# A change to a kernel

A Trainium2 kernel in Tile. Each change is traced through the code before it is run; then its result is given, and at the end why.

## The inputs

From the reference program:

~~~python
kernel_name = 'mk_prb_d1_jaxref_r4_515a58'
~~~

The reference program's inputs, by name, type and shape:

~~~text
L0_attn_hidden_states: float32 [1, 2048, 512]
L0_attn_w_qkv: float32 [1536, 512]
L0_attn_w_o: float32 [512, 512]
L0_ffn_gate_W_packed: int32 [4096, 256]
L0_ffn_gate_scales: float32 [4096, 16]
L0_ffn_up_W_packed: int32 [4096, 256]
L0_ffn_up_scales: float32 [4096, 16]
L0_ffn_down_W_packed: int32 [512, 2048]
L0_ffn_down_scales: float32 [512, 128]
~~~

## The kernel

This version passes the check below.

~~~python
import math
from contextlib import ExitStack
import concourse.bass as bass
import concourse.tile as tile
from concourse import mybir
from concourse._compat import with_exitstack
from concourse.masks import make_causal_mask, make_identity
F16 = mybir.dt.float16
BF16 = mybir.dt.bfloat16
F32 = mybir.dt.float32
F32R = mybir.dt.float32r
I32 = mybir.dt.int32
AF = mybir.ActivationFunctionType
ALU = mybir.AluOpType
AX = mybir.AxisListType
PSUM = bass.MemoryType.PSUM
P = 128
S = 2048
H = 512
HEADS = 16
D = H // HEADS
NT = S // P
TB = 512
NTB = S // TB
NK = H // P
NOG = H // P
NP = HEADS // 2
FF = 4096
GN = 512
NG = FF // GN
NC = GN // P
EPS = 1e-5
MASKED = -3.0e38
GELU_A = math.sqrt(0.044715)
GELU_B = 0.7978845608028654
SPLIT = 2.0**-12
HIGH = 0xFFFFF000 - (1 << 32)
HIGH_SCALE = (1.0 + SPLIT) / 4.0
MIXED_SCALE = -0.25 / SPLIT
STEPS = NTB * (NTB + 1) * 2
@with_exitstack
def block_kernel(
    ctx: ExitStack,
    tc: tile.TileContext,
    x: bass.AP,
    w_qk: bass.AP,
    w_v: bass.AP,
    w_o: bass.AP,
    packed: bass.AP,
    scales: bass.AP,
    out: bass.AP,
):
    nc = tc.nc
    const = ctx.enter_context(tc.tile_pool(name="const", bufs=1))
    ident = const.tile([P, P], F32, tag="ident", name="ident")
    make_identity(nc, ident)
    mask_qk = const.tile([P, TB], F32, tag="mask_qk", name="mask_qk")
    nc.vector.memset(mask_qk[:, : TB - P], 0.0)
    make_causal_mask(nc, mask_qk[:, TB - P :], mask_val=MASKED)
    ident_h = const.tile([P, P], BF16, tag="ident_h", name="ident_h")
    nc.vector.tensor_copy(ident_h, ident)
    ones_h = const.tile([P, P], BF16, tag="ones_h", name="ones_h")
    nc.vector.memset(ones_h, 1.0)
    ones = const.tile([P, D], F32, tag="ones", name="ones")
    nc.vector.memset(ones, 1.0)
    late = ctx.enter_context(tc.tile_pool(name="late", bufs=1, side="right"))
    aT = [
        [late.tile([P, TB], F32, tag=f"aT{og}_{b}", name=f"aT{og}_{b}") for b in range(NTB)]
        for og in range(NOG)
    ]
    norm_stack = ExitStack()
    norm = norm_stack.enter_context(tc.tile_pool(name="norm", bufs=1, side="right"))
    xnT = [norm.tile([P, NK, TB], F32, tag=f"xnT{b}", name=f"xnT{b}") for b in range(NTB)]
    with (
        tc.manual_schedule(),
        tc.tile_pool(name="small", bufs=4) as small,
        tc.tile_pool(name="wa", bufs=2) as wa,
        tc.tile_pool(name="vals", bufs=1) as vals,
        tc.tile_pool(name="qk", bufs=8) as qkp,
        tc.tile_pool(name="tops", bufs=4) as topsp,
        tc.tile_pool(name="neg", bufs=6) as negp,
        tc.tile_pool(name="probs", bufs=4) as probs,
        tc.tile_pool(name="sums", bufs=5) as sump,
        tc.tile_pool(name="clip", bufs=2) as clipp,
        tc.tile_pool(name="ps_s", bufs=3, space=PSUM) as ps_s,
        tc.tile_pool(name="ps_t", bufs=3, space=PSUM) as ps_t,
        tc.tile_pool(name="ps_m", bufs=1, space=PSUM) as ps_m,
    ):
        turn = [0]
        def spare(dtype, name):
            i = (turn[0] + 1) % 2
            return ps_m.tile([P, TB], dtype, tag=f"m{i}", name=name)
        v = [vals.tile([P, 4, H], F32, tag=f"v{b}", name=f"v{b}") for b in range(NTB)]
        parts = [vals.tile([P, 4, P], BF16, tag=f"parts{i}", name=f"parts{i}") for i in range(4)]
        for i in range(4):
            nc.gpsimd.memset(parts[i], 0.0)
        def load_qk(og):
            w = wa.tile([P, NK, 2, P], F32, tag="wqk", name=f"wqk{og}")
            nc.sync.dma_start(out=w, in_=w_qk[og].rearrange("p (k a o) -> p k a o", k=NK, a=2))
            return w
        qT, kT = {}, {}
        def project(og, b, which):
            w = wqk[og]
            ps = spare(F32, f"ps_qk{og}_{b}_{which}")
            for k in range(NK):
                nc.tensor.matmul(
                    ps,
                    lhsT=w[:, k, which, :],
                    rhs=xnT[b][:, k, :],
                    start=(k == 0),
                    stop=(k == NK - 1),
                )
            t = qkp.tile([P, TB], F32, tag=f"qk{which}", name=f"qk{which}_{og}_{b}")
            (qT, kT)[which][og, b] = t
            if which == 0:
                nc.scalar.activation(t, ps, AF.Copy, scale=1.0 / math.sqrt(D))
            else:
                nc.scalar.copy(t, ps)
        items = [(p, qb) for p in range(NP) for qb in range(NTB)]
        units = []
        for p, qb in items:
            units += [(p, qb, i, c) for i in range(4) for c in range(qb)]
            units += [(p, qb, i, qb) for i in reversed(range(4))]
        steps = [(p, qb, kt) for p, qb in items for kt in range(4 * qb + 4)]
        left = {(p, qb): 4 * (qb + 1) for p, qb in items}
        tops, negs = {}, {}
        def rows_of(p, h):
            j = 2 * (p % 2) + h
            return slice(D * j, D * (j + 1))
        def score_rows(n):
            p, qb, i, c = units[n]
            w = TB if c < qb else (i + 1) * P
            tiles = []
            for h in range(2):
                rows = rows_of(p, h)
                ps = ps_s.tile([P, TB], F32, tag="s", name=f"ps_s{n}_{h}")
                nc.tensor.matmul(
                    ps[:, :w],
                    lhsT=qT[p // 2, qb][rows, i * P : (i + 1) * P],
                    rhs=kT[p // 2, c][rows, :w],
                    start=True,
                    stop=True,
                )
                tiles.append(ps)
            return tiles
        def maxima(n, tiles):
            p, qb, i, c = units[n]
            if (p, qb) not in tops:
                tops[p, qb] = topsp.tile([P, 4, 2, NTB], F32, tag="tops", name=f"tops{p}_{qb}")
            w = TB if c < qb else (i + 1) * P
            for h, ps in enumerate(tiles):
                top = tops[p, qb][:, i, h, c : c + 1]
                if c == qb:
                    nc.vector.tensor_tensor_reduce(
                        ps[:, :w], ps[:, :w], mask_qk[:, TB - w :], 1.0, MASKED,
                        ALU.add, ALU.max, top,
                    )
                else:
                    nc.vector.tensor_reduce(top, ps[:, :w], AX.X, ALU.max)
            left[p, qb] -= 1
            if left[p, qb] == 0:
                split(n, p, qb)
        due = []
        def split(n, p, qb):
            negm = negp.tile([P, 4, 2], F32, tag="negm", name=f"negm{p}_{qb}")
            nc.vector.tensor_reduce(
                negm, tops[p, qb][:, :, :, : qb + 1], AX.X, ALU.max, negate=True
            )
            buf = parts[2 * (p % 2) + len(negs) % 2]
            part = buf.rearrange("p i (h w) -> p i h w", h=4)[:, :, 2 * (p % 2) : 2 * (p % 2) + 2]
            copy = buf.rearrange("p i (h w) -> p i h w", h=4)[:, :, :2] if p == NP - 1 else None
            for j in range(3):
                nc.gpsimd.tensor_copy(part[:, :, :, j], negm)
                if copy is not None:
                    nc.gpsimd.tensor_copy(copy[:, :, :, j], part[:, :, :, j])
                if j < 2:
                    nc.gpsimd.tensor_tensor(negm, negm, part[:, :, :, j], ALU.subtract)
            due.append((n + 3, p, qb, buf))
        def rows_from_parts():
            _, p, qb, buf = due.pop(0)
            pt = spare(BF16, f"pm{p}_{qb}")
            for i in range(4):
                nc.tensor.transpose(pt[:, i * P : (i + 1) * P], buf[:, i, :], ident_h)
            negs[p, qb] = negp.tile([P, TB], BF16, tag="neg", name=f"neg{p}_{qb}")
            nc.scalar.copy(negs[p, qb], pt)
        def copy_last():
            for b in range(NTB):
                for t, src in ((qT, qT[NOG - 1, b]), (kT, kT[NOG - 1, b])):
                    which = "01"[t is kT]
                    t[NOG, b] = qkp.tile([P, TB], F32, tag=f"qk{which}", name=f"qk{which}c{b}")
                    nc.sync.dma_start(out=t[NOG, b][:64], in_=src[64:])
        def score_cols(n, other=False):
            p, qb, kt = steps[n]
            c0 = max(0, kt - 4 * qb) * P
            tiles = []
            pool = ps_s if other else ps_t
            for h in range(2):
                first = rows_of(0 if other else p, h).start
                rows = slice(first, first + 3)
                ps = pool.tile([P, TB], F32, tag="s" if other else "t", name=f"ps_t{n}_{h}")
                nc.tensor.matmul(
                    ps[:, c0:],
                    lhsT=ones_h[rows, :],
                    rhs=negs[p, qb][rows, c0:],
                    start=True,
                    stop=False,
                )
                tiles.append(ps)
            return tiles
        def add_scores(n, tiles, other=False):
            p, qb, kt = steps[n]
            c0 = max(0, kt - 4 * qb) * P
            og = NOG if other else p // 2
            for h, ps in enumerate(tiles):
                rows = rows_of(0 if other else p, h)
                nc.tensor.matmul(
                    ps[:, c0:],
                    lhsT=kT[og, kt // 4][rows, (kt % 4) * P : (kt % 4 + 1) * P],
                    rhs=qT[og, qb][rows, c0:],
                    start=False,
                    stop=True,
                )
        def exponentials(n, tiles):
            p, qb, kt = steps[n]
            c0 = max(0, kt - 4 * qb) * P
            prob = probs.tile([P, 2, TB], F32, tag="prob", name=f"prob{n}")
            if kt < 4 * qb:
                for h, ps in enumerate(tiles):
                    nc.scalar.activation(prob[:, h, :], ps, AF.Exp)
                return prob
            clip = clipp.tile([P, 2, P], F32, tag="clip", name=f"clip{n}")
            for h, ps in enumerate(tiles):
                nc.scalar.activation(clip[:, h], ps[:, c0 : c0 + P], AF.Relu, scale=-1.0)
                if c0 + P < TB:
                    nc.scalar.activation(prob[:, h, c0 + P :], ps[:, c0 + P :], AF.Exp)
            diag = prob[:, :, c0 : c0 + P]
            nc.scalar.activation(diag, clip, AF.Exp, scale=-1.0)
            nc.gpsimd.affine_select(
                out=diag,
                in_=diag,
                compare_op=ALU.is_ge,
                fill=0.0,
                base=0,
                pattern=[[0, 2], [1, P]],
                channel_multiplier=-1,
            )
            return prob
        avs, sums = {}, {}
        def attend(n, prob):
            p, qb, kt = steps[n]
            if kt == 0:
                turn[0] = (NTB * p + qb) % 2
                avs[p, qb] = ps_m.tile([P, TB], F32, tag=f"m{turn[0]}", name=f"av{p}_{qb}")
            av = avs[p, qb]
            c0 = max(0, kt - 4 * qb) * P
            for h in range(4):
                head = 2 * p + h % 2
                nc.tensor.matmul(
                    av[D * h : D * (h + 1), c0:],
                    lhsT=v[kt // 4][:, kt % 4, D * head : D * (head + 1)] if h < 2 else ones,
                    rhs=prob[:, h % 2, c0:],
                    start=(kt == 0),
                    stop=(kt == 4 * qb + 3),
                )
            if kt == 4 * qb + 3:
                full.append((p, qb))
        full, invert = [], []
        def keep_attention():
            p, qb = full.pop(0)
            av = avs[p, qb]
            og, half = p // 2, slice(64 * (p % 2), 64 * (p % 2 + 1))
            if p % 2 == 0:
                sums[og, qb] = sump.tile([P, TB], F32, tag="sums", name=f"sums{og}_{qb}")
            nc.scalar.copy(aT[og][qb][half], av[:64])
            nc.vector.tensor_copy(sums[og, qb][half], av[64:])
            if p % 2 == 1:
                invert.extend((og, qb, i) for i in range(4))
        def normalize_attention():
            og, qb, i = invert.pop(0)
            part = sums[og, qb][:, i * P : (i + 1) * P]
            nc.vector.reciprocal(part, part)
            dst = aT[og][qb][:, i * P : (i + 1) * P]
            nc.gpsimd.tensor_tensor(dst, dst, part, ALU.mult)
        wqk = {0: None}
        with (
            tc.tile_pool(name="x", bufs=1) as xp,
            tc.tile_pool(name="xn", bufs=2) as xnp,
        ):
            xs = []
            for t in range(NT):
                xt = xp.tile([P, H], F32, tag=f"x{t % 8}", name=f"x{t}")
                nc.sync.dma_start(out=xt, in_=x[t * P : (t + 1) * P, :])
                xs.append(xt)
                if t == 3:
                    wqk[0] = load_qk(0)
                    wv = xp.tile([P, NK, H], F32, tag="wv", name="wv")
                    nc.sync.dma_start(out=wv, in_=w_v.rearrange("p (k o) -> p k o", k=NK))
            wqk[1] = load_qk(1)
            mvs, rstds = {}, {}
            def statistics(b):
                mv = small.tile([P, 4, 2], F32, tag="mv", name=f"mv{b}")
                for i in range(4):
                    st = small.tile([P, 6], F32, tag="st", name=f"st{b}_{i}")
                    nc.vector.bn_stats(st, xs[4 * b + i])
                    nc.vector.bn_aggr(mv[:, i, :], st)
                ve = small.tile([P, 4], F32, tag="ve", name=f"ve{b}")
                nc.vector.tensor_scalar(ve, mv[:, :, 1], EPS, None, ALU.add)
                sd = small.tile([P, 4], F32, tag="sd", name=f"sd{b}")
                nc.scalar.activation(sd, ve, AF.Sqrt)
                q = small.tile([P, 4], F32, tag="q", name=f"q{b}")
                nc.vector.reciprocal(q, sd)
                nc.vector.tensor_tensor(q, q, ve, ALU.mult)
                nc.vector.tensor_tensor(q, q, sd, ALU.add)
                nc.vector.tensor_scalar(q, q, 0.5, None, ALU.mult)
                rstd = small.tile([P, 4], F32, tag="rstd", name=f"rstd{b}")
                nc.vector.reciprocal(rstd, q)
                mvs[b], rstds[b] = mv, rstd
            def normalize(b, i):
                xn = xnp.tile([P, NK, 8, 16], F32, tag="xn", name=f"xn{b}_{i}")
                nc.vector.tensor_scalar(
                    xn,
                    xs[4 * b + i].rearrange("p (b r k) -> p k r b", b=16, r=8),
                    mvs[b][:, i, 0:1],
                    rstds[b][:, i : i + 1],
                    ALU.subtract,
                    ALU.mult,
                )
                pt = ps_t.tile([P, TB], F32, tag="t", name=f"ptx{b}_{i}")
                for k in range(NK):
                    nc.tensor.transpose(
                        pt[:, k * P : (k + 1) * P], xn[:, k].rearrange("p r b -> p (r b)"), ident
                    )
                nc.scalar.copy(
                    xnT[b][:, :, i * P : (i + 1) * P],
                    pt.rearrange("p (k t) -> p k t", k=NK),
                )
            def project_values(t):
                ps = ps_m.tile([P, H], F32, tag="m0", name=f"ps_v{t}")
                for k in range(NK):
                    nc.tensor.matmul(
                        ps,
                        lhsT=xnT[t // 4][:, k, (t % 4) * P : (t % 4 + 1) * P],
                        rhs=wv[:, k, :],
                        start=(k == 0),
                        stop=(k == NK - 1),
                    )
                nc.scalar.copy(v[t // 4][:, t % 4, :], ps)
            statistics(0)
            for i in range(4):
                normalize(0, i)
            done = 0
            for b in range(NTB):
                if b + 1 < NTB:
                    statistics(b + 1)
                project(0, b, 0)
                if b + 1 < NTB:
                    normalize(b + 1, 0)
                project(0, b, 1)
                for i in range(4):
                    if i > 0 and b + 1 < NTB:
                        normalize(b + 1, i)
                    for n in range(done, done + b + 1):
                        if due and n >= due[0][0]:
                            rows_from_parts()
                        ps = score_rows(n)
                        if n == done:
                            project_values(4 * b + i)
                        maxima(n, ps)
                    done += b + 1
        pending, waiting = [], False
        last = len(steps) - STEPS
        for n, (p, qb, kt) in enumerate(steps[:last]):
            og, own = p // 2, n % (2 * STEPS)
            if due and n + STEPS >= due[0][0]:
                rows_from_parts()
            ps = score_cols(n)
            ps_max = score_rows(n + STEPS)
            add_scores(n, ps)
            if len(pending) == 2:
                attend(*pending.pop(0))
            prob = exponentials(n, ps)
            maxima(n + STEPS, ps_max)
            if waiting:
                keep_attention()
            waiting = bool(full)
            pending.append((n, prob))
            if invert and kt < 4 * qb:
                normalize_attention()
            if og + 1 < NOG and own % 4 == 0 and 4 <= own <= 32:
                project(og + 1, own // 8 if own % 8 else own // 8 - 1, (own // 4) % 2)
            if own == 36 and og + 2 < NOG:
                wqk[og + 2] = load_qk(og + 2)
            if n == last - STEPS:
                copy_last()
        while due:
            rows_from_parts()
        for n in range(last, len(steps), 2):
            two = [score_cols(n), score_cols(n + 1, other=True)]
            add_scores(n, two[0])
            add_scores(n + 1, two[1], other=True)
            for _ in range(2):
                attend(*pending.pop(0))
            for i in range(2):
                pending.append((n + i, exponentials(n + i, two[i])))
            if waiting:
                keep_attention()
            waiting = bool(full)
            if invert:
                normalize_attention()
        while pending:
            attend(*pending.pop(0))
        while full:
            keep_attention()
        while invert:
            normalize_attention()
    lmp = ctx.enter_context(tc.tile_pool(name="lm", bufs=1, reuse_waits="tile"))
    accp = ctx.enter_context(tc.tile_pool(name="acc", bufs=1, reuse_waits="tile"))
    wdp = ctx.enter_context(tc.tile_pool(name="wd", bufs=2, reuse_waits="tile"))
    stage = ctx.enter_context(tc.tile_pool(name="stage", bufs=3, reuse_waits="tile"))
    tp = ctx.enter_context(tc.tile_pool(name="deq", bufs=2, reuse_waits="tile"))
    gup = ctx.enter_context(tc.tile_pool(name="gu", bufs=4, reuse_waits="tile"))
    ps_f = ctx.enter_context(tc.tile_pool(name="ps_f", bufs=8, space=PSUM))
    def bank(name):
        return ps_f.tile([P, TB], F32, tag="f", name=name)
    W = 2 * P
    def load_words(g, m, j):
        words = packed[g].rearrange("p (m c n) -> p m c n", m=3, c=2)[:, m]
        scale = scales[g].rearrange("b (m n) -> b m n", m=3)[:, m]
        pk = stage.tile([P, W], I32, tag="pk", name=f"pk{g}_{m}_{j}")
        if m < 2:
            cols = slice(j * P, (j + 1) * P)
            nc.sync.dma_start(out=pk.rearrange("p (c n) -> p c n", c=2), in_=words[:, :, cols])
        else:
            cols = slice((j % 2) * W, (j % 2 + 1) * W)
            nc.sync.dma_start(out=pk, in_=words[:, j // 2, cols])
        n = cols.stop - cols.start
        sc = stage.tile([P, W], F32, tag="sc", name=f"sc{g}_{m}_{j}")
        for r in range(8):
            nc.sync.dma_start(out=sc[16 * r : 16 * (r + 1), :n], in_=scale[:, cols])
        return pk, sc
    gu, wd = {}, {}
    def piece(g, m, j, staged):
        key = f"{g}_{m}_{j}"
        pk, sc = staged
        code = tp.tile([P, W], I32, tag="code", name=f"code{key}")
        nc.vector.tensor_scalar(code, pk, 0xFF, None, ALU.bitwise_and)
        yield 0.29
        spread = tp.tile([P, W], I32, tag="spread", name=f"spread{key}")
        nc.vector.scalar_tensor_tensor(
            spread, code, 12, code, ALU.logical_shift_left, ALU.bitwise_or
        )
        yield 0.43
        y = tp.tile([P, W], I32, tag="code", name=f"y{key}")
        nc.vector.tensor_scalar(
            y, spread, 9, 0x0E000E00, ALU.logical_shift_left, ALU.bitwise_and
        )
        yield 0.29
        nc.vector.tensor_scalar(y, y, 0x40004000, None, ALU.bitwise_or)
        yield 0.29
        nc.vector.tensor_scalar(
            spread, spread, 12, 0x80008000 - (1 << 32), ALU.logical_shift_left, ALU.bitwise_and
        )
        yield 0.29
        y16 = y.bitcast(F16)
        mag = tp.tile([P, W], I32, tag="mag", name=f"mag{key}")
        mag16 = mag.bitcast(F16)
        nc.vector.tensor_scalar(mag16, y16, 4.0, -4.0, ALU.min, ALU.add)
        yield 0.29
        nc.vector.tensor_tensor(mag16, mag16, y16, ALU.add)
        yield 0.43
        nc.vector.tensor_tensor(mag, mag, spread, ALU.bitwise_or)
        if m == 2:
            cols = slice((j % 2) * W, (j % 2 + 1) * W)
            for nib in range(2):
                c = 2 * (j // 2) + nib
                if (g, c) not in wd:
                    wd[g, c] = wdp.tile([P, H], F32, tag=f"wd{nib}", name=f"wd{g}_{c}")
                codes = mag16.rearrange("p (n nib) -> p nib n", nib=2)[:, nib]
                nc.gpsimd.tensor_tensor(wd[g, c][:, cols], codes, sc, ALU.mult)
            yield 0.43
            return
        w = tp.tile([P, NK, P], F32, tag="w", name=f"w{key}")
        for c in range(2):
            nc.gpsimd.tensor_tensor(
                w[:, 2 * c : 2 * c + 2],
                mag16.rearrange("p (c n nib) -> p c nib n", c=2, nib=2)[:, c],
                sc[:, :P].unsqueeze(1).to_broadcast([P, 2, P]),
                ALU.mult,
            )
        yield 0.43
        yield None
        parts = gup.tile([P, 3, NK, P], F32R, tag="gu", name=f"gu{key}")
        high = tp.tile([P, NK, P], F32, tag="high", name=f"high{key}")
        nc.vector.tensor_scalar(high.bitcast(I32), w.bitcast(I32), HIGH, None, ALU.bitwise_and)
        nc.gpsimd.tensor_tensor(parts[:, 1], w, high, ALU.subtract)
        nc.scalar.activation(parts[:, 2], high, AF.Copy, scale=SPLIT)
        nc.scalar.copy(parts[:, 0], high)
        nc.gpsimd.tensor_tensor(
            parts[:, 2], parts[:, 2].bitcast(F32), parts[:, 1].bitcast(F32), ALU.subtract
        )
        gu[g, m, j] = parts
        yield 0.43
    pieces = [(0, 0, 0), (0, 1, 0), (0, 2, 0)]
    for g in range(NG):
        for j in range(0, NC, 2):
            pieces += [(g, 0, j + 1), (g, 1, j + 1), (g, 2, j + 1)]
            h, i = (g, j + 2) if j + 2 < NC else (g + 1, 0)
            if h < NG:
                pieces += [(h, 0, i), (h, 1, i), (h, 2, i)]
    staged = []
    def fetch():
        if pieces:
            staged.append((pieces[0], load_words(*pieces.pop(0))))
    def weights():
        rest, made = None, 0
        while True:
            if made < limit[0]:
                key, words = staged.pop(0)
                ops = piece(*key, words)
                for i, cost in enumerate(ops):
                    if cost is None:
                        break
                    yield cost
                    if i == 3 and rest is not None:
                        yield from rest
                        rest = None
                fetch()
                made += 1
                if key[1] < 2:
                    rest = ops
            else:
                if rest is not None:
                    yield from rest
                    rest = None
                yield None
    work = weights()
    budget, limit = [0.0], [3]
    def advance(us):
        budget[0] = min(budget[0] + us, us + 0.3)
        while budget[0] > 0:
            cost = next(work)
            if cost is None:
                return
            budget[0] -= cost
    def need(made):
        while not made():
            assert next(work) is not None
    lm = [lmp.tile([P, 2, NK, TB], F32R, tag=f"lm{b}", name=f"lm{b}") for b in range(NTB)]
    xh = {}
    def end(rest):
        if rest is not None:
            for _ in rest:
                pass
    def token_rest(b, k):
        x, low, mixed = xnT[b][:, k], lm[b][:, 0, k], lm[b][:, 1, k]
        high = tp.tile([P, TB], F32, tag="high", name=f"highx{b}_{k}")
        nc.vector.tensor_scalar(high.bitcast(I32), x.bitcast(I32), HIGH, None, ALU.bitwise_and)
        nc.gpsimd.tensor_tensor(low, x, high, ALU.subtract)
        yield
        nc.vector.scalar_tensor_tensor(
            mixed, high, SPLIT, low.bitcast(F32), ALU.mult, ALU.subtract
        )
        nc.scalar.activation(low, low.bitcast(F32), AF.Copy, scale=1.0 / SPLIT)
    def token_high(b, k):
        xh[b, k] = late.tile([P, TB], F32R, tag=f"aT{k}_{b}", name=f"xh{b}_{k}")
        nc.vector.scalar_tensor_tensor(
            xh[b, k], lm[b][:, 0, k].bitcast(F32), -SPLIT, xnT[b][:, k], ALU.mult, ALU.add
        )
    with tc.manual_schedule():
        wo = []
        for og in range(0, NOG, 2):
            t = gup.tile([P, 3, NK, P], F32, tag="gu", name=f"wo{og}")
            for i in range(2):
                wo.append(t[:, i].rearrange("p k o -> p (k o)"))
                nc.sync.dma_start(out=wo[og + i], in_=w_o[og + i])
        acc = [accp.tile([P, H], F32, tag=f"acc{t}", name=f"acc{t}") for t in range(NT)]
        for t in range(NT):
            nc.sync.dma_start(out=acc[t], in_=x[t * P : (t + 1) * P, :])
            if t in (1, 2, 3):
                fetch()
        tokens = None
        for t in range(NT):
            po = bank(f"po{t}")
            for og in range(NOG):
                nc.tensor.matmul(
                    po,
                    lhsT=aT[og][t // 4][:, (t % 4) * P : (t % 4 + 1) * P],
                    rhs=wo[og],
                    start=(og == 0),
                    stop=(og == NOG - 1),
                )
            nc.vector.tensor_tensor(acc[t], acc[t], po, ALU.add)
            end(tokens)
            tokens = token_rest(t // 4, t % 4)
            next(tokens)
            if t >= 4:
                token_high(t // 4 - 1, t % 4)
            if t >= 3:
                advance(0.9)
        need(lambda: (0, 0, 0) in gu and (0, 1, 0) in gu)
        end(tokens)
        for k in range(NK):
            token_high(NTB - 1, k)
        norm_stack.close()
        ip = ctx.enter_context(
            tc.tile_pool(name="inter", bufs=10, side="right", reuse_waits="tile")
        )
        ep = ctx.enter_context(tc.tile_pool(name="elem", bufs=2, side="right", reuse_waits="tile"))
        def combine(ps, dst, name):
            t = ep.tile([P, TB], F32, tag="t", name=f"t{name}")
            nc.scalar.activation(t, ps[0], AF.Copy, scale=HIGH_SCALE)
            nc.vector.scalar_tensor_tensor(dst, ps[1], MIXED_SCALE, t, ALU.mult, ALU.add)
        def products(g, m, j, b):
            ps = [bank(f"gu{g}_{m}_{j}_{b}_{i}") for i in range(2)]
            parts = gu[g, m, j]
            for k in range(NK):
                for dst, i, mov, start, stop in (
                    (ps[0], 0, xh[b, k], k == 0, False),
                    (ps[0], 1, lm[b][:, 0, k], False, k == NK - 1),
                    (ps[1], 2, lm[b][:, 1, k], k == 0, k == NK - 1),
                ):
                    nc.tensor.matmul(dst, lhsT=parts[:, i, k], rhs=mov, start=start, stop=stop)
            return ps
        inters = {}
        def gate_and_up(g, j, b):
            name = f"{g}_{j}_{b}"
            need(lambda: (g, 0, j) in gu and (g, 1, j) in gu)
            ps = products(g, 0, j, b)
            down()
            gate = ep.tile([P, TB], F32, tag="gate", name=f"gate{name}")
            combine(ps, gate, f"g{name}")
            e = ep.tile([P, TB], F32, tag="e", name=f"e{name}")
            nc.scalar.activation(e, gate, AF.Square, scale=GELU_A)
            advance(0.5)
            nc.vector.scalar_tensor_tensor(e, e, 1.0, gate, ALU.add, ALU.mult)
            nc.scalar.activation(e, e, AF.Tanh, scale=GELU_B)
            add()
            ps = products(g, 1, j, b)
            down()
            nc.vector.scalar_tensor_tensor(gate, e, 1.0, gate, ALU.add, ALU.mult)
            advance(0.8)
            inter = ip.tile([P, TB], F32, tag="inter", name=f"inter{name}")
            combine(ps, inter, f"u{name}")
            nc.vector.scalar_tensor_tensor(inter, gate, 0.5, inter, ALU.mult, ALU.mult)
            inters[g, j, b] = inter
            if j % 2 == 1:
                downs.extend((g, j, 4 * b + i) for i in range(4))
            add()
            advance(1.4)
        downs, adds = [], []
        def down():
            if not downs:
                return
            g, j, t = downs.pop(0)
            po = bank(f"pd{g}_{j}_{t}")
            for c in (j - 1, j):
                nc.tensor.matmul(
                    po,
                    lhsT=inters[g, c, t // 4][:, (t % 4) * P : (t % 4 + 1) * P],
                    rhs=wd[g, c],
                    start=(c == j - 1),
                    stop=(c == j),
                )
            adds.append((g, j, t, po))
        def add():
            if not adds:
                return
            g, j, t, po = adds.pop(0)
            nc.vector.scalar_tensor_tensor(acc[t], po, 0.25, acc[t], ALU.mult, ALU.add)
            if (g, j) == (NG - 1, NC - 1):
                nc.sync.dma_start(out=out[t * P : (t + 1) * P, :], in_=acc[t])
        for g in range(NG):
            for j in range(NC):
                for b in range(NTB):
                    limit[0] = min(3 * (NC * g + j + 2), 3 * NC * NG)
                    gate_and_up(g, j, b)
        while downs:
            down()
            add()
def _arranged(a):
    import numpy as np
    x = np.asarray(a["L0_attn_hidden_states"]).reshape(S, H)
    w = np.asarray(a["L0_attn_w_qkv"])
    w_qk = w[: 2 * H].reshape(2, NOG, P, 16, 8, 4)
    w_qk = w_qk.transpose(1, 4, 3, 5, 0, 2).reshape(NOG, P, NK * 2 * P)
    w_v = w[2 * H :].reshape(H, 16, 8, 4).transpose(2, 1, 3, 0).reshape(P, NK * H)
    w_o = np.asarray(a["L0_attn_w_o"]).T.reshape(NOG, P, H)
    def wide(w):
        w = np.asarray(w).reshape(NG, 16, 8, 4, 16, 8, 2)
        return w.transpose(0, 5, 4, 6, 3, 2, 1).reshape(NG, P, 2 * GN)
    def wide_scales(s):
        return np.asarray(s).reshape(NG, 16, 8, 4, 16).transpose(0, 4, 3, 2, 1).reshape(NG, 16, GN)
    wd = np.asarray(a["L0_ffn_down_W_packed"]).reshape(H, NG, 16, 8, 2)
    wd = wd.transpose(1, 3, 2, 4, 0).reshape(NG, P, 2 * H)
    sd = np.asarray(a["L0_ffn_down_scales"]).reshape(H, NG, 16).transpose(1, 2, 0)
    packed = np.concatenate(
        [wide(a["L0_ffn_gate_W_packed"]), wide(a["L0_ffn_up_W_packed"]), wd], axis=2
    )
    scales = np.concatenate(
        [wide_scales(a["L0_ffn_gate_scales"]), wide_scales(a["L0_ffn_up_scales"]), sd], axis=2
    )
    named = {
        "x": x, "w_qk": w_qk, "w_v": w_v, "w_o": w_o, "packed": packed, "scales": scales
    }
    return {n: np.ascontiguousarray(v) for n, v in named.items()}
def kernel(**inputs):
    import concourse.bacc as bacc
    from concourse.bass_utils import run_bass_kernel_spmd
    arrays = _arranged(inputs)
    nc = bacc.Bacc("TRN2", target_bir_lowering=False, num_devices=1, dynamic_dma_scratch_size=1024)
    args = [
        nc.dram_tensor(n, v.shape, mybir.dt.from_np(v.dtype), kind="ExternalInput").ap()
        for n, v in arrays.items()
    ]
    out = nc.dram_tensor("out", (S, H), F32, kind="ExternalOutput").ap()
    with tile.TileContext(nc) as tc:
        block_kernel(tc, *args, out)
    r = run_bass_kernel_spmd(nc, [arrays], core_ids=[0])
    return r.results[0]["out"].reshape(1, S, H)
~~~

## The check

Each version is built for the chip and then run in the instruction-level simulator with its race detector on. The run must end, and the outputs must be finite and agree with the reference within bounds. A version can fail by a data race, a semaphore race, a deadlock, NaN or inf, wrong values, a read of memory that it has not written, or a refusal by the build. The simulator fills memory that was never written with NaN and refuses most reads of bytes that still belong to an earlier tile. Tile gives a tile its slot at its first write; tiles of one tag take their slots in the order in which the code first writes them, while other ready work may be reordered; a deadlock over slots is found when the kernel is built.

## Change 1, to the kernel above

~~~diff
--- before.py
+++ after.py
@@ -76,9 +76,9 @@
         tc.tile_pool(name="small", bufs=4) as small,
         tc.tile_pool(name="wa", bufs=2) as wa,
         tc.tile_pool(name="vals", bufs=1) as vals,
-        tc.tile_pool(name="qk", bufs=8) as qkp,
-        tc.tile_pool(name="tops", bufs=4) as topsp,
-        tc.tile_pool(name="neg", bufs=6) as negp,
+        tc.tile_pool(name="qk", bufs=9) as qkp,
+        tc.tile_pool(name="tops", bufs=6) as topsp,
+        tc.tile_pool(name="neg", bufs=8) as negp,
         tc.tile_pool(name="probs", bufs=4) as probs,
         tc.tile_pool(name="sums", bufs=5) as sump,
         tc.tile_pool(name="clip", bufs=2) as clipp,
@@ -100,6 +100,9 @@
             return w
         qT, kT = {}, {}
         def project(og, b, which):
+            for _ in project_halves(og, b, which):
+                pass
+        def project_halves(og, b, which):
             w = wqk[og]
             ps = spare(F32, f"ps_qk{og}_{b}_{which}")
             for k in range(NK):
@@ -110,30 +113,34 @@
                     start=(k == 0),
                     stop=(k == NK - 1),
                 )
+                if k == 1:
+                    yield
             t = qkp.tile([P, TB], F32, tag=f"qk{which}", name=f"qk{which}_{og}_{b}")
             (qT, kT)[which][og, b] = t
             if which == 0:
                 nc.scalar.activation(t, ps, AF.Copy, scale=1.0 / math.sqrt(D))
             else:
                 nc.scalar.copy(t, ps)
-        items = [(p, qb) for p in range(NP) for qb in range(NTB)]
-        units = []
-        for p, qb in items:
-            units += [(p, qb, i, c) for i in range(4) for c in range(qb)]
-            units += [(p, qb, i, qb) for i in reversed(range(4))]
-        steps = [(p, qb, kt) for p, qb in items for kt in range(4 * qb + 4)]
-        left = {(p, qb): 4 * (qb + 1) for p, qb in items}
+            yield
+        units, steps = [], []
+        for qb in range(NTB):
+            units += [(qb, i, c) for i in range(4) for c in range(qb)]
+            units += [(qb, i, qb) for i in reversed(range(4))]
+            steps += [(qb, kt) for kt in range(4 * qb + 4)]
+        left = {(p, qb): 4 * (qb + 1) for p in range(NP) for qb in range(NTB)}
         tops, negs = {}, {}
         def rows_of(p, h):
             j = 2 * (p % 2) + h
             return slice(D * j, D * (j + 1))
-        def score_rows(n):
-            p, qb, i, c = units[n]
+        def tile_of(pool, name):
+            return pool.tile([P, TB], F32, tag="s" if pool is ps_s else "t", name=name)
+        def score_rows(p, n, pool):
+            qb, i, c = units[n]
             w = TB if c < qb else (i + 1) * P
             tiles = []
             for h in range(2):
                 rows = rows_of(p, h)
-                ps = ps_s.tile([P, TB], F32, tag="s", name=f"ps_s{n}_{h}")
+                ps = tile_of(pool, f"ps_s{p}_{n}_{h}")
                 nc.tensor.matmul(
                     ps[:, :w],
                     lhsT=qT[p // 2, qb][rows, i * P : (i + 1) * P],
@@ -143,8 +150,8 @@
                 )
                 tiles.append(ps)
             return tiles
-        def maxima(n, tiles):
-            p, qb, i, c = units[n]
+        def maxima(p, n, tiles):
+            qb, i, c = units[n]
             if (p, qb) not in tops:
                 tops[p, qb] = topsp.tile([P, 4, 2, NTB], F32, tag="tops", name=f"tops{p}_{qb}")
             w = TB if c < qb else (i + 1) * P
@@ -159,76 +166,74 @@
                     nc.vector.tensor_reduce(top, ps[:, :w], AX.X, ALU.max)
             left[p, qb] -= 1
             if left[p, qb] == 0:
-                split(n, p, qb)
-        due = []
-        def split(n, p, qb):
+                split(p, qb)
+        due, tick = [], [0]
+        def split(p, qb):
             negm = negp.tile([P, 4, 2], F32, tag="negm", name=f"negm{p}_{qb}")
             nc.vector.tensor_reduce(
                 negm, tops[p, qb][:, :, :, : qb + 1], AX.X, ALU.max, negate=True
             )
-            buf = parts[2 * (p % 2) + len(negs) % 2]
+            buf = parts[2 * (p % 2) + qb % 2]
             part = buf.rearrange("p i (h w) -> p i h w", h=4)[:, :, 2 * (p % 2) : 2 * (p % 2) + 2]
-            copy = buf.rearrange("p i (h w) -> p i h w", h=4)[:, :, :2] if p == NP - 1 else None
             for j in range(3):
                 nc.gpsimd.tensor_copy(part[:, :, :, j], negm)
-                if copy is not None:
-                    nc.gpsimd.tensor_copy(copy[:, :, :, j], part[:, :, :, j])
                 if j < 2:
                     nc.gpsimd.tensor_tensor(negm, negm, part[:, :, :, j], ALU.subtract)
-            due.append((n + 3, p, qb, buf))
+            due.append((tick[0] + 3, p, qb, buf))
         def rows_from_parts():
             _, p, qb, buf = due.pop(0)
-            pt = spare(BF16, f"pm{p}_{qb}")
+            og, half = p // 2, slice(64 * (p % 2), 64 * (p % 2 + 1))
+            if p < 2:
+                pt = ps_t.tile([P, TB], BF16, tag="t", name=f"pm{p}_{qb}")
+            else:
+                pt = spare(BF16, f"pm{p}_{qb}")
             for i in range(4):
                 nc.tensor.transpose(pt[:, i * P : (i + 1) * P], buf[:, i, :], ident_h)
-            negs[p, qb] = negp.tile([P, TB], BF16, tag="neg", name=f"neg{p}_{qb}")
-            nc.scalar.copy(negs[p, qb], pt)
-        def copy_last():
-            for b in range(NTB):
-                for t, src in ((qT, qT[NOG - 1, b]), (kT, kT[NOG - 1, b])):
-                    which = "01"[t is kT]
-                    t[NOG, b] = qkp.tile([P, TB], F32, tag=f"qk{which}", name=f"qk{which}c{b}")
-                    nc.sync.dma_start(out=t[NOG, b][:64], in_=src[64:])
-        def score_cols(n, other=False):
-            p, qb, kt = steps[n]
+            if (og, qb) not in negs:
+                negs[og, qb] = negp.tile([P, TB], BF16, tag="neg", name=f"neg{og}_{qb}")
+            nc.scalar.copy(negs[og, qb][half], pt[half])
+        def rows_when_due():
+            if due and tick[0] >= due[0][0]:
+                rows_from_parts()
+            tick[0] += 1
+        def score_cols(p, n, pool):
+            qb, kt = steps[n]
             c0 = max(0, kt - 4 * qb) * P
             tiles = []
-            pool = ps_s if other else ps_t
             for h in range(2):
-                first = rows_of(0 if other else p, h).start
+                first = rows_of(p, h).start
                 rows = slice(first, first + 3)
-                ps = pool.tile([P, TB], F32, tag="s" if other else "t", name=f"ps_t{n}_{h}")
+                ps = tile_of(pool, f"ps_t{p}_{n}_{h}")
                 nc.tensor.matmul(
                     ps[:, c0:],
                     lhsT=ones_h[rows, :],
-                    rhs=negs[p, qb][rows, c0:],
+                    rhs=negs[p // 2, qb][rows, c0:],
                     start=True,
                     stop=False,
                 )
                 tiles.append(ps)
             return tiles
-        def add_scores(n, tiles, other=False):
-            p, qb, kt = steps[n]
+        def add_scores(p, n, tiles):
+            qb, kt = steps[n]
             c0 = max(0, kt - 4 * qb) * P
-            og = NOG if other else p // 2
             for h, ps in enumerate(tiles):
-                rows = rows_of(0 if other else p, h)
+                rows = rows_of(p, h)
                 nc.tensor.matmul(
                     ps[:, c0:],
-                    lhsT=kT[og, kt // 4][rows, (kt % 4) * P : (kt % 4 + 1) * P],
-                    rhs=qT[og, qb][rows, c0:],
+                    lhsT=kT[p // 2, kt // 4][rows, (kt % 4) * P : (kt % 4 + 1) * P],
+                    rhs=qT[p // 2, qb][rows, c0:],
                     start=False,
                     stop=True,
                 )
-        def exponentials(n, tiles):
-            p, qb, kt = steps[n]
+        def exponentials(p, n, tiles):
+            qb, kt = steps[n]
             c0 = max(0, kt - 4 * qb) * P
-            prob = probs.tile([P, 2, TB], F32, tag="prob", name=f"prob{n}")
+            prob = probs.tile([P, 2, TB], F32, tag="prob", name=f"prob{p}_{n}")
             if kt < 4 * qb:
                 for h, ps in enumerate(tiles):
                     nc.scalar.activation(prob[:, h, :], ps, AF.Exp)
                 return prob
-            clip = clipp.tile([P, 2, P], F32, tag="clip", name=f"clip{n}")
+            clip = clipp.tile([P, 2, P], F32, tag="clip", name=f"clip{p}_{n}")
             for h, ps in enumerate(tiles):
                 nc.scalar.activation(clip[:, h], ps[:, c0 : c0 + P], AF.Relu, scale=-1.0)
                 if c0 + P < TB:
@@ -246,10 +251,10 @@
             )
             return prob
         avs, sums = {}, {}
-        def attend(n, prob):
-            p, qb, kt = steps[n]
+        def attend(p, n, prob):
+            qb, kt = steps[n]
             if kt == 0:
-                turn[0] = (NTB * p + qb) % 2
+                turn[0] = (NTB * p + qb) % 2 if p < NP - 2 else p % 2
                 avs[p, qb] = ps_m.tile([P, TB], F32, tag=f"m{turn[0]}", name=f"av{p}_{qb}")
             av = avs[p, qb]
             c0 = max(0, kt - 4 * qb) * P
@@ -315,6 +320,7 @@
                 rstd = small.tile([P, 4], F32, tag="rstd", name=f"rstd{b}")
                 nc.vector.reciprocal(rstd, q)
                 mvs[b], rstds[b] = mv, rstd
+            xns = {}
             def normalize(b, i):
                 xn = xnp.tile([P, NK, 8, 16], F32, tag="xn", name=f"xn{b}_{i}")
                 nc.vector.tensor_scalar(
@@ -325,7 +331,10 @@
                     ALU.subtract,
                     ALU.mult,
                 )
-                pt = ps_t.tile([P, TB], F32, tag="t", name=f"ptx{b}_{i}")
+                xns[b, i] = xn
+            def flip(b, i):
+                pt = ps_m.tile([P, TB], F32, tag=f"m{i % 2 if b == 0 else 0}", name=f"ptx{b}_{i}")
+                xn = xns.pop((b, i))
                 for k in range(NK):
                     nc.tensor.transpose(
                         pt[:, k * P : (k + 1) * P], xn[:, k].rearrange("p r b -> p (r b)"), ident
@@ -334,7 +343,7 @@
                     xnT[b][:, :, i * P : (i + 1) * P],
                     pt.rearrange("p (k t) -> p k t", k=NK),
                 )
-            def project_values(t):
+            def value_halves(t):
                 ps = ps_m.tile([P, H], F32, tag="m0", name=f"ps_v{t}")
                 for k in range(NK):
                     nc.tensor.matmul(
@@ -344,67 +353,77 @@
                         start=(k == 0),
                         stop=(k == NK - 1),
                     )
+                    if k == 1:
+                        yield
                 nc.scalar.copy(v[t // 4][:, t % 4, :], ps)
+                yield
             statistics(0)
             for i in range(4):
                 normalize(0, i)
-            done = 0
+                flip(0, i)
+            later = [(1, b, which) for b in range(NTB) for which in range(2)]
+            n = 0
             for b in range(NTB):
                 if b + 1 < NTB:
                     statistics(b + 1)
+                    normalize(b + 1, 0)
                 project(0, b, 0)
-                if b + 1 < NTB:
-                    normalize(b + 1, 0)
                 project(0, b, 1)
                 for i in range(4):
-                    if i > 0 and b + 1 < NTB:
-                        normalize(b + 1, i)
-                    for n in range(done, done + b + 1):
-                        if due and n >= due[0][0]:
-                            rows_from_parts()
-                        ps = score_rows(n)
-                        if n == done:
-                            project_values(4 * b + i)
-                        maxima(n, ps)
-                    done += b + 1
+                    if b + 1 < NTB:
+                        flip(b + 1, i)
+                    full_width = [value_halves(4 * b + i)] * 2
+                    if b >= 2:
+                        full_width += [project_halves(*later.pop(0))] * 2
+                    for j in range(b + 1):
+                        rows_when_due()
+                        tiles = [score_rows(0, n, ps_s), score_rows(1, n, ps_t)]
+                        for p in range(2):
+                            maxima(p, n, tiles[p])
+                        if j == 0 and i < 3 and b + 1 < NTB:
+                            normalize(b + 1, i + 1)
+                        n += 1
+                        for _ in range(-(-len(full_width) // (b + 1 - j))):
+                            next(full_width.pop(0))
         pending, waiting = [], False
-        last = len(steps) - STEPS
-        for n, (p, qb, kt) in enumerate(steps[:last]):
-            og, own = p // 2, n % (2 * STEPS)
-            if due and n + STEPS >= due[0][0]:
-                rows_from_parts()
-            ps = score_cols(n)
-            ps_max = score_rows(n + STEPS)
-            add_scores(n, ps)
+        for m in range((NP - 2) * STEPS):
+            p, n = divmod(m, STEPS)
+            ahead = p + 3 if p % 2 == 0 else p + 1
+            og, own = p // 2, m % (2 * STEPS)
+            rows_when_due()
+            ps = score_cols(p, n, ps_t)
+            ps_max = score_rows(ahead, n, ps_s)
+            add_scores(p, n, ps)
             if len(pending) == 2:
                 attend(*pending.pop(0))
-            prob = exponentials(n, ps)
-            maxima(n + STEPS, ps_max)
+            prob = exponentials(p, n, ps)
+            maxima(ahead, n, ps_max)
             if waiting:
                 keep_attention()
             waiting = bool(full)
-            pending.append((n, prob))
+            pending.append((p, n, prob))
+            qb, kt = steps[n]
             if invert and kt < 4 * qb:
                 normalize_attention()
-            if og + 1 < NOG and own % 4 == 0 and 4 <= own <= 32:
-                project(og + 1, own // 8 if own % 8 else own // 8 - 1, (own // 4) % 2)
-            if own == 36 and og + 2 < NOG:
+            if og > 0 and og + 1 < NOG and own in (1, 2, 6, 8, 16, 18):
+                i = (1, 2, 6, 8, 16, 18).index(own)
+                project(og + 1, i // 2 + 1, i % 2)
+            if og + 2 < NOG and own in (76, 78):
+                project(og + 2, 0, (own - 76) // 2)
+            if og + 2 < NOG and own == 20:
                 wqk[og + 2] = load_qk(og + 2)
-            if n == last - STEPS:
-                copy_last()
         while due:
             rows_from_parts()
-        for n in range(last, len(steps), 2):
-            two = [score_cols(n), score_cols(n + 1, other=True)]
-            add_scores(n, two[0])
-            add_scores(n + 1, two[1], other=True)
+        for n in range(STEPS):
+            two = [score_cols(NP - 2, n, ps_t), score_cols(NP - 1, n, ps_s)]
+            for i in range(2):
+                add_scores(NP - 2 + i, n, two[i])
             for _ in range(2):
                 attend(*pending.pop(0))
             for i in range(2):
-                pending.append((n + i, exponentials(n + i, two[i])))
-            if waiting:
+                pending.append((NP - 2 + i, n, exponentials(NP - 2 + i, n, two[i])))
+            while full:
                 keep_attention()
-            waiting = bool(full)
             if invert:
                 normalize_attention()
         while pending:
~~~

### Trace

1. The diff, hunk by hunk.
 - Pools: `qk` 8 to 9, `tops` 4 to 6, `neg` 6 to 8.
 - `project` becomes a drain of `project_halves`, which yields after k=1 and at the end (`spare` bank m0 or m1, tags qk0/qk1).
 - `units` and `steps` lose p; `score_rows`, `maxima` and others take p, and `score_rows` and `score_cols` also a pool (tags s, t).
 - `split` picks `parts[2 * (p % 2) + qb % 2]` and drops the copy; `due` runs on `tick`.
 - `negs` is keyed by (og, qb), written in halves; `copy_last` goes.
 - `attend` puts p=6,7 on banks m0 and m1.
 - `normalize` splits into `normalize` and `flip` (m0/m1); values become `value_halves` (m0).
 - The prelude scores pairs 0 and 1; the main loop runs p=0..5 with `ahead`; the last loop runs 6 and 7 together.

2. Space. The attention phase in KiB: const 3.1, late 32, norm 32, small 0.75, wa 8, vals 36, qk 18×2=36, tops 0.75, neg 8.25, probs 16, sums 10, clip 2, x/wv/xn 28, about 213. The unchanged feed-forward phase, which builds, holds const 3.1, late 32, norm 32, lm 64, acc 32, wd 8, stage 6, deq 14, gu 24, about 215. The new sum is below one that already fits. PSUM is still 3+3+2=8 banks.

3. Are all pairs scored before use? The prelude covers p=0,1. `ahead` for p=0..5 gives 3,2,5,4,7,6. STEPS is 4·5·2=40, equal to both list lengths. Each (p, qb) takes 4(qb+1) units, so `left` reaches zero at n=3, 11, 23, 39. All c ≤ qb of `tops` are written before the reduction reads `: qb + 1`.

4. Due times. At iteration n of the prelude tick is n before and n+1 after `rows_when_due`, so a split at n is due at n+4. Two entries arrive together and leave at n+4 and n+5: (0,0) at 7, (1,0) at 8. The qb3 pair from n=39 leaves at m=3 and 4; pair 0 reads it at n=24, pair 1 later. Is `parts` overwritten early? parts[0] takes qb0 at n=3 and qb2 at n=23, after the transpose at 7. In the main loop p=3's qb0 writes parts[2] at m=3, whose previous content (qb2 of p=1) left at n=28. p=2's qb3 splits at m=79 and leaves at m=83, before its use at n=24 of p=2. p=6's qb3 is emptied by `while due`.

5. Half tiles. Does a read meet an unwritten half of `neg`? The part columns for p lie at 32·(2(p%2)+h)+j, which the transpose turns into rows 64(p%2)+32h+j. `negs[og, qb][half] = pt[half]` writes rows 0..63 or 64..127. `score_cols` reads `rows_of(p, h)` start plus 3, inside the half written for that p. The other columns of `buf` are zero from the memset. Tile slots: og0 and og1 fill 8; neg(2,0) is first written at p=2, n=7, when og0's readers (p=0,1) are already earlier in the order. No cycle there.

6. qk slots. `later` has 8 entries, four popped at b=2 and four at b=3, giving og1 complete: 8 tiles per tag. (1,3,·) needs xnT[3], flipped during b=2. At m=76,78 project(2,0,·) takes slot 9, with wqk[2] loaded at own 20 into wqk0's slot, last used at b=3. At og=1 own 1 og0's four are free. Needs: p=5 unit n=0 wants (2,0), present; n=4 wants (2,1), made at own 1 and 2; n=12 wants (2,2), own 6 and 8; n=24 wants (2,3), own 16 and 18. At own 76, og1's 4 plus og2's 4 plus one is 9 at most. Enough.

7. Prelude banks. Can an open half accumulation share a bank with another tile? At b=1 the value halves fall at j=0 and 1; at b=2 the counts are 2,1,1; at b=3 they are 1,1,1,1. The list is empty before the next `flip`, which also uses m0. `project_halves` holds m1 (turn 0), and the only other m1 candidate, the transpose of maxima for p<2, goes to `ps_t`. The Trainium skill says a first matmul clears written bits over its own bank only, so interleaved groups in different banks keep their sums. The x tiles: normalize(1,3) at b=0, i=2 releases x7 ahead of statistics(3), so the load queue moves; xn has at most two live.

8. Main-loop banks. `attend` at iteration n handles step n-2. Step 3 is attended at n=5; at n=6 the new av opens in m1 and `keep_attention` empties m0, before a project at own 6 takes m0. At own 1 turn is 1 and spare is m0, free; at own 2 av(p,0) opens in m0, the old av in m1 is kept, then project takes m1. Own 8, 16 and 18 follow keeps at 6 and 14. The pm tiles at n=3, 7, 15, 27 fall one or more iterations after keeps at 2, 6, 14, 26. Tag t takes pm plus two in one trip, exactly 3.

9. Last loop. Can av(7,0) collide with av(5,3) in m1? At n=0 pending holds (5,38) and (5,39); the second fills `full`, and `while full` copies it out before n=1 opens m0 and m1. At n=4 both step 3 tiles finish and are kept, and n=5 reopens both banks. `keep_attention` pops p=6 first, so sums[3,qb] exists for p=7. Inverts drain one per iteration; (2,3) takes n=0..3, before (3,0) is added at n=4. sums never exceeds 5 live: at p=2, n=6 the four of og0 plus one. probs: two attended before two new ones, so 4 suffice.

10. Row tiles. p=7 now uses rows 64..127 while p=6 uses 0..63. The Trainium skill's tiling page lets different row groups run together, and its PSUM page forbids two row tiles writing one bank at once. Each head has its own tile, and its `ones_h` matmul (start partition 96 at most) and score matmul share one 32-row group. Nothing is shared.

11. No fault was found. The riskiest new access is the odd half of the shared `neg` tile; `nc.scalar.copy(negs[og, qb][half], pt[half])`, emitted before the first read of those rows, closes it. The slot counts of qk (9) and tag t (3) are sufficient. The forecast is a pass.

Verdict before the run: it passes the check (chance of passing: 85 in 100).

### Result

The version passed the check. It also gave the right result on a Trainium2 chip.

## Why change 1 passed

A near version deadlocked:

~~~text
DeadlockException: Deadlock detected!
Tile wqk3_3595 (needed by I-3596, InstDMACopy from kernel.py::99) is waiting for a slot of tag 'wqk' of pool 'wa' (bufs=2); all of that tag's slots are held by wqk1_193, wqk2_1697.
Tile pm0_2_984 (needed by I-985, InstMatmult from kernel.py::188) is waiting for a slot of tag 'm1' of pool 'ps_m' (bufs=1); all of that tag's slots are held by ps_qk1_2_0_981.
If the tiles on a line above must be live at the same time, raise bufs= for their tag or give some of them another tag.
  line 732, in kernel: with tile.TileContext(nc) as tc:
~~~

From that version to this one:

~~~diff
--- before.py
+++ after.py
@@ -184,5 +184,8 @@
             _, p, qb, buf = due.pop(0)
             og, half = p // 2, slice(64 * (p % 2), 64 * (p % 2 + 1))
-            pt = spare(BF16, f"pm{p}_{qb}")
+            if p < 2:
+                pt = ps_t.tile([P, TB], BF16, tag="t", name=f"pm{p}_{qb}")
+            else:
+                pt = spare(BF16, f"pm{p}_{qb}")
             for i in range(4):
                 nc.tensor.transpose(pt[:, i * P : (i + 1) * P], buf[:, i, :], ident_h)
~~~

The fragile place is the prelude's half-emitted projection. With `turn[0]` at 0, `spare` gives bank m1, and `project_halves` keeps it from k=0 until the copy after its second half.

At b=3, i=0 the list holds two value halves and two projection halves over four units. So n=24 and n=25 run the value halves, and n=26 runs the first half of `project_halves(1, 2, 0)`, which opens `ps_qk1_2_0` in m1. Pair (0, 2) splits at n=23 with tick 24, so it is due at tick 27. At n=27 `rows_when_due()` comes before the second half.

In the near version the transpose takes `spare`, so `pm0_2` needs m1 while its holder can only finish behind it in the code's order. The message names that pair: `pm0_2_984` waits on m1, held by `ps_qk1_2_0_981`. The `wqk3` line is likely a consequence: the stuck projection still holds `wqk1`.

The line `pt = ps_t.tile([P, TB], BF16, tag="t", name=f"pm{p}_{qb}")` for p < 2 breaks the cycle: tag t has three slots, and pair 1's scores take two. The rule is in the code and message: m1 has `bufs=1`. Before change 1, `project` emitted all four matmuls and the copy together, so nothing came between.

The trace in hindsight. The forecast was right. Step 7 decided it: it saw that an open projection half holds m1 and that `ps_t` takes the transpose. It did not run n=27, the one trip where they meet.

Step 7, "the only other m1 candidate", is false: `project(0, b, which)`, `flip(0, 1)` and `flip(0, 3)` also take m1, but none is emitted while a half is open.

Step 9, "the four of og0 plus one", is false: at p=2, n=6 only `sums` (0, 3) and (1, 0) are live, so two of five slots.

The pass settles the doubts over the counts of qk and tag t.

To carry over. When a matmul group is split by a yield, list every tile of the same single-slot tag that the caller can emit between the halves, running the due times by hand. Under `tc.manual_schedule()`, one such tile first written by a matmul or transpose, whose slot frees only after the second half, deadlocks the build.
